# A change to a kernel

A Trainium2 kernel in raw Bass. Each change is traced through the code before it is run; then its result is given, and at the end why.

## The kernel

This version passes the check below. Parts that the changes do not touch are left out, as marked.

~~~python
import concourse.bass as bass
from concourse import mybir
from contextlib import ExitStack
N, E = 500, 16500
D, DE0, DE1 = 256, 128, 64
H0, KH = 64, 32
HEADS, C = 8, 32
EPS = 1e-5
P = 128
NB, NP = 4, 125
A = 2
STEPS = -(-E // (P * A * 2))
GR = 2 * STEPS
CH = GR * A
# ... lines 15 to 20 left out
WIN = 6
# ... lines 22 to 31 left out
XW = KI * WIN
CS = CH * WIN
ROUNDS = -(-N // WIN)
# ... lines 35 to 41 stand in the diff
F = mybir.dt.float32
FR = mybir.dt.float32r
I32 = mybir.dt.int32
ALU = mybir.AluOpType
ACT = mybir.ActivationFunctionType
AX = mybir.AxisListType.X
class Chain:
    def __init__(self, eng, sem):
        self.eng, self.sem, self.n = eng, sem, 0
# ... lines 51 to 54 left out
    def wait(self):
        self.eng.wait_ge(self.sem, self.n)
    def link(self, ins):
        self(ins)
# ... lines 59 to 82 stand in the diff
    ch.link(nc.vector.tensor_scalar(tmp, tmp, -0.5, 1.5, ALU.mult, ALU.add))
    ch.link(nc.vector.tensor_tensor(rs, rs, tmp, ALU.mult))
def build(nc, a, out):
    mtab = nc.dram_tensor("mtab", [N, 2 * H0], F, kind="Internal").ap()
    qtab = nc.dram_tensor("qtab", [N, D], F, kind="Internal").ap()
    ktab = nc.dram_tensor("ktab", [N + WIN1, 2 * D], F, kind="Internal").ap()
# ... lines 89 to 92 left out
    lo_i_d = nc.dram_tensor("lo_i_d", [CH], I32, kind="Internal").ap()
    lo_d = nc.dram_tensor("lo_d", [CH], F, kind="Internal").ap()
    span_d = nc.dram_tensor("span_d", [CH], F, kind="Internal").ap()
    node_d = nc.dram_tensor("node_d", [CS], F, kind="Internal").ap()
    ctx = ExitStack()
    with ctx:
        def sb(name, shape, dt=F, c=ctx):
            return c.enter_context(nc.sbuf_tensor(name, shape, dt))
# ... lines 101 to 105 left out
        s.ps = [psum[:, i, :] for i in range(8)]
        s.ident = sb("ident", [P, P])
        s.xres = sb("xres", [NP, NB, D])
# ... lines 109 to 114 left out
        s.lo_i = sb("lo_i", [1, CH], I32)
        s.start = sb("start", [1, CH], I32)
        s.node = sb("node", [PC, NPC])
        s.wn = sb("wn", [P, STEPS])
        s.wn0 = sb("wn0", [P, STEPS])
        s.iota_n = sb("iota_n", [P, N])
        s.iota_w = sb("iota_w", [P, WIN])
# ... lines 122 to 128 stand in the diff
        s.T0 = sb("T0", [KI, H0])
        stage_nodes0(nc, a, s, mtab, lo_d, lo_i_d, span_d, node_d, src_d, dst_d, ktab, vtab)
        stage_edges0(nc, a, s, mtab, eh_d)
        s.QT = sb("QT", [NP, NB, 2, D], FR)
# ... lines 133 to 145 left out
def stage_nodes0(nc, a, s, mtab, lo_d, lo_i_d, span_d, node_d, src_d, dst_d, ktab, vtab):
    with ExitStack() as ctx:
        def sb(name, shape, dt=F):
# ... lines 149 to 174 stand in the diff
        drf = sb("drf", [STEPS, C4, P])
        srf = sb("srf", [STEPS, C4, P])
        lo = sb("lo", [STEPS, C4])
        lo_i = sb("lo_ii", [STEPS, C4], I32)
        lox = sb("lox", [STEPS, C4, R1])
        hi = sb("hi", [STEPS, C4])
        span = sb("span", [STEPS, C4])
        nodes = sb("nodes", [STEPS, C4, WIN])
        lob = sb("lob", [P, CH])
        dst_i = sb("dst_i", [P, CH], I32)
        spans = sb("spans", [1, CH])
# ... lines 186 to 190 left out
        zero = sb("zero_rows", [WIN1, 2 * D])
        lox_ready = sem("lox_ready")
        wn_done = sem("wn_done")
# ... lines 194 to 199 stand in the diff
        edge_in = sem("edge_in")
# ... lines 201 to 238 stand in the diff
            act.dma_start(s.kw1[:, :], a["kw1"]).then_inc(edge_in, 16)
            act.dma_start(s.kb1[:, :], a["kb1"]).then_inc(edge_in, 16)
# ... lines 241 to 264 stand in the diff
            ch(nc.gpsimd.memset(s.ident[:, :], 0.0))
            ch(nc.gpsimd.iota(s.iota_n[:, :], pattern=[[1, N]], base=0, channel_multiplier=0, allow_small_or_imprecise_dtypes=True))
            ch(nc.gpsimd.iota(s.iota_w[:, :], pattern=[[1, WIN]], base=0, channel_multiplier=0, allow_small_or_imprecise_dtypes=True))
# ... lines 268 to 273 stand in the diff
        @block.vector
# ... lines 275 to 280 stand in the diff
            nc.vector.tensor_copy(srf[:, :, :], sr[:, :, :]).then_inc(rows_ready, 1)
            ch.wait()
            ch(nc.vector.tensor_reduce(lo[:, :], drf[:, :, :], AX, ALU.min))
            ch.link(nc.vector.tensor_reduce(hi[:, :], drf[:, :, :], AX, ALU.max))
            ch(nc.vector.tensor_copy(lo_i[:, :], lo[:, :]))
            ch(nc.vector.tensor_tensor(span[:, :], hi[:, :], lo[:, :], ALU.subtract))
# ... lines 287 to 324 stand in the diff
            ve.wait_ge(wn_done, 1)
            ch(nc.vector.tensor_scalar(s.wn[:, :], s.ps[3][:, 0:STEPS], slot[:, :], None, ALU.add))
            ch(nc.vector.tensor_scalar(s.wn0[:, :], s.ps[3][:, 0:STEPS], slot[:, :], None, ALU.add))
            ve.wait_ge(win_in, 64)
            ch(nc.vector.tensor_copy(s.start[:, :], s.lo_i[:, :]))
            ch(nc.vector.tensor_tensor(s.dl[:, :], s.dl[:, :], lob[:, :], ALU.subtract))
            ch.link(nc.vector.tensor_reduce(span1[:, :], spans[:, :], AX, ALU.max))
            for win, rounds in ((WIN, s.rounds), (WIN1, s.rounds1)):
                ch.link(nc.vector.tensor_scalar(over[:, :], s.iota_n[0:1, 0:ROUNDS], float(win), float(win), ALU.mult, ALU.add))
# ... lines 334 to 365 stand in the diff
            return ctx.enter_context(nc.sbuf_tensor(name, shape, dt))
        def sem(name):
            return ctx.enter_context(nc.semaphore(name))
# ... lines 369 to 379 left out
        X = each(sb, "X", [P, A, 2, KI, WIN], FR)
# ... lines 381 to 403 left out
        ut_kept = sem("ut_kept")
        u_done = sem("u_done")
        u_kept = sem("u_kept")
# ... lines 407 to 412 stand in the diff
        FREE = BUF0
        LOADS = sum(SEGMENTS[1:])
        YW = XW + WIN
        def rounds(eng):
# ... lines 417 to 422 stand in the diff
            def store(r, t, u):
                g = t * BUF0 + u
                sp.wait_ge(eh_ready, r * GR + g + (FREE + 1))
                sp.dma_start(eh_d[:, ds(g, 1), :].rearrange("p g e -> p (g e)"), eh[u][:, :].bitcast(F)).then_inc(eh_out[u], 16)
            with sp.Fori(0, rounds(sp)) as r:
# ... lines 428 to 438 left out
                    store(r, STEPS0 - 1, u)
                for u in range(BUF0):
                    sp.wait_ge(eh_out[u], (r + 1) * (16 * STEPS0))
# ... lines 442 to 447 stand in the diff
                        g = t * BUF0 + u
                        pl.wait_ge(idx_ready, r * GR + g + 1)
                        for c in range(A):
                            pl.wait_ge(bt_done, (r * GR + g) * A + c + 1)
                            pl.sem_inc(waited, 1)
                            pl.indirect_dma_start(mg[u][:, c, :].bitcast(F), None, mtab, bass.IndirectOffsetOnAxis(idx[u][:, c:c + 1], 0))\
                              .then_inc(mg_in[u][c], 16)
        @block.tensor
        def _(pe):
# ... lines 457 to 460 left out
            def hidden(r, t, u):
# ... lines 462 to 464 left out
                nc.tensor.matmul(s.ps[3 + u][0:KH, 0:GE], s.kw1[:, :], ea[u][:, 0, :], start=True, stop=True).then_inc(hidT_done, 1)
# ... lines 466 to 489 left out
            def columns(v):
                return slice(SEG_START[v] * STEP_COLS, SEG_START[v + 1] * STEP_COLS)
# ... lines 492 to 546 left out
        def _(act):
# ... lines 548 to 554 left out
            def prepare(r, t, u):
# ... lines 556 to 558 left out
                nc.scalar.activation(hidT[u][:, :], s.ps[3 + u][0:KH, 0:GE], ACT.Relu, bias=s.kb1[:, :]).then_inc(hidT_kept, 1)
# ... lines 560 to 562 left out
                nc.scalar.activation(hi[u][DE1:P, :].bitcast(FR), ea[u][DE1:P, 1, :], ACT.Copy).then_inc(hi_ready, 1)
            def keep(r, t, u):
# ... lines 565 to 569 left out
                nc.scalar.activation(CT[:, ds(at, A * WIN)].rearrange("p (c w) -> p c w", c=A),
                                     s.ps[u][0:KI, 0:A * YW].rearrange("p (c y) -> p c y", c=A)[:, :, XW:YW], ACT.Copy).then_inc(bt_kept, 1)
# ... lines 572 to 577 left out
            def keep_UT(r, v):
                act.wait_ge(ut_done, r * SEGS + (v + 1))
                nc.scalar.activation(UT[:, SEG_START[v] * STEP_COLS:SEG_START[v + 1] * STEP_COLS], s.ps[6][0:H0, 0:SEGMENTS[v] * STEP_COLS],
                                     ACT.Copy).then_inc(ut_kept, 1)
# ... lines 582 to 586 left out
            with act.Fori(0, rounds(act)) as r:
# ... lines 588 to 607 left out
                nc.scalar.activation(U[:, 0, :, :].rearrange("p a j -> p (a j)"), s.ps[7][0:PC, 0:NPC * H0], ACT.Copy).then_inc(u_kept, 1)
# ... lines 609 to 611 left out
        def _(ve):
            ve.sem_inc(eh_ready, FREE)
            ve.sem_inc(wh_ready, FREE)
            with ve.Fori(0, rounds(ve)) as r:
                with ve.Fori(0, STEPS0) as t:
                    for u in range(BUF0):
# ... lines 618 to 624 left out
                        nc.vector.tensor_tensor(wh[u][:, :, 0:KH], s.ps[3 + u][:, GE:GE + A * KH].rearrange("p (a i) -> p a i", a=A),
                                                s.w[:, ds(g * A, A)].unsqueeze(2).to_broadcast([P, A, KH]), ALU.mult).then_inc(wh_ready, 1)
                        ve.wait_ge(wh_ready, n + (FREE + 1))
                        nc.vector.tensor_copy(wp[u][:, 0, :, :].bitcast(FR), wh[u][:, :, :]).then_inc(wp_ready, 1)
                        ve.wait_ge(hi_ready, n + 1)
                        nc.vector.tensor_tensor(eh[u][DE1:P, :], ea[u][DE1:P, 1, :], hi[u][DE1:P, :], ALU.subtract).then_inc(eh_ready, 1)
                        ve.wait_ge(wp_ready, n * 2 + 1)
                        nc.vector.tensor_tensor(wp[u][:, 1, :, :].bitcast(FR), wh[u][:, :, :], wp[u][:, 0, :, :], ALU.subtract).then_inc(wp_ready, 1)
                        ve.wait_ge(wp_ready, n * 2 + 2)
                        for c in range(A):
                            nc.vector.tensor_tensor(X[u][:, c, :, :, :], wp[u][:, :, c, :].unsqueeze(3).to_broadcast([P, 2, KI, WIN]),
                                                    mask[u][:, c, :].unsqueeze(1).unsqueeze(1).to_broadcast([P, 2, KI, WIN]),
                                                    ALU.mult).then_inc(x_ready, 1)
# ... lines 638 to 641 left out
                nc.vector.tensor_tensor(U[:, 1, :, :].rearrange("p a j -> p (a j)"), s.ps[7][0:PC, 0:NPC * H0],
                                        U[:, 0, :, :].rearrange("p a j -> p (a j)").bitcast(F), ALU.subtract).then_inc(u_kept, 1)
# ... lines 644 to 647 left out
                nc.vector.tensor_tensor(s.updT[:, :], s.ps[6][0:H0, 0:N], s.updT[:, :], ALU.add).then_inc(round_done, 1)
                ve.wait_ge(round_done, r + 1)
def stage_nodes1(nc, a, s, qtab, ktab, src_d, dst_d):
    with ExitStack() as ctx:
        def sb(name, shape, dt=F):
# ... lines 653 to 665 stand in the diff
        kf = sb("kf", [NP, NB, D])
        hi_ready = sem("k_hi_ready")
        sum_ready = sem("k_sum_ready")
        q_ready = sem("q_ready")
        updR = sb("updR", [H0, N])
        w_in = sem("w_in")
        vec_in = sem("vec1_in")
        upd_ready = sem("upd_ready")
        out0_done = sem("out0_done")
        h_ready = sem("h1_ready")
        hT_done = sem("h1T_done")
        hT_ready = sem("h1T_ready")
        qkv_done = sem("qkv_done")
        k_ready = sem("k_ready")
        We = sb("We", [P, D])
# ... lines 681 to 690 stand in the diff
            sp.dma_start(vec[:, :, :].rearrange("p a d -> p (a d)"), a["vecs1"].to_broadcast([NP, len(VECS1) * D])).then_inc(vec_in, 16)
            for i, n in enumerate(("Wk", "Wq", "Wv")):
                sp.dma_start(W[:, :, i, :], a[n].rearrange("(k p) j -> p k j", p=P)).then_inc(w_in, 16)
# ... lines 694 to 696 left out
            for c in range(2 * A):
                sp.dma_start(s.dstb[c * R1:(c + 1) * R1, :, :], chunks[c:c + 1, :, :].to_broadcast([R1, STEPS, P])).then_inc(rows_in, 16)
            sp.dma_start(s.srcb[:, :, :], src_d.rearrange("(t c e) -> c t e", c=2 * A, e=P)[2 * A - 1:2 * A, :, :].to_broadcast([NP, STEPS, P])).then_inc(rows_in, 16)
            sp.wait_ge(rows_in, 16 * (2 * A + 1))
            sp.wait_ge(k_ready, 1)
            sp.dma_start(ktab[0:N, :].rearrange("(b p) d -> p b d", p=NP), s.kparts[:, :, :, :].rearrange("p b h d -> p b (h d)")).then_inc(s.k_out, 16)
            sp.wait_ge(q_ready, 1)
# ... lines 704 to 715 stand in the diff
            act.activation(s.vf[:, :, :].rearrange("p (a b) d -> p a (b d)", a=2), s.psum[0:NP, 0:2, :], ACT.Copy)
        @block.tensor
        def _(pe):
            pe.wait_ge(upd_ready, 1)
            for b in range(NB):
                last = nc.tensor.matmul(s.ps[b // 2][0:NP, (b % 2) * D:(b % 2 + 1) * D], updR[:, b * NP:(b + 1) * NP], s.w2s[:, :],
                                        start=True, stop=True)
            last.then_inc(out0_done, 1)
# ... lines 724 to 730 stand in the diff
            for i in range(3):
# ... lines 732 to 738 stand in the diff
        def _(ve):
            ch = Chain(ve, dve)
            nv = {n: vec[:, i, :] for i, n in enumerate(VECS1)}
            ve.wait_ge(vec_in, 16)
            ch.link(nc.vector.tensor_tensor(kb[:, :], nv["bk"], nv["be"], ALU.add))
            ve.wait_ge(out0_done, 1)
            for b in range(2):
# ... lines 746 to 752 stand in the diff
            nc.vector.tensor_copy(s.Wp[:, 0, :], We[:, :]).then_inc(wh_ready, 1)
            nc.vector.memset(s.alpha[:, :, :], 0.0)
            ve.wait_ge(wh_ready, 1)
            nc.vector.tensor_tensor(s.Wp[:, 1, :], We[:, :], s.Wp[:, 0, :].bitcast(F), ALU.subtract)
            def with_bias(i, bias, to, ready):
                ve.wait_ge(qkv_done, i + 1)
                nc.vector.tensor_tensor(to.rearrange("p (a b) d -> p a b d", a=2), s.psum[0:NP, (4, 6)[i]:(6, 8)[i], :].rearrange("p a (b d) -> p a b d", b=2),
                                        bias.unsqueeze(1).unsqueeze(1).to_broadcast([NP, 2, 2, D]), ALU.add).then_inc(ready, 1)
            with_bias(0, kb[:, :], kf[:, :, :], sum_ready)
            ve.wait_ge(hi_ready, 1)
            nc.vector.tensor_tensor(s.kparts[:, :, 1, :].bitcast(FR), kf[:, :, :], s.kparts[:, :, 0, :], ALU.subtract).then_inc(k_ready, 1)
# ... lines 764 to 767 left out
def stage_scores(nc, a, s, qtab, ktab, vtab, eh_d):
    with ExitStack() as ctx:
        def sb(name, shape, dt=F):
            return ctx.enter_context(nc.sbuf_tensor(name, shape, dt))
        def sem(name):
# ... lines 773 to 779 stand in the diff
        mt = each(sb, "mt", PAIRS, [P, P], FR)
        vb = sb("vb", [NP, NB, D])
        vparts = sb("vparts", [NP, NB, 2, D])
        ohT = each(sb, "ohT", PE_PAIRS, [NP, NB, P], FR)
# ... lines 784 to 790 left out
        v_out = sem("v_out")
# ... lines 792 to 811 left out
        def window(eng, t, u, c, ready=None):
            first = eng.value_load(s.start[0:1, ds((t * BUF1 + u) * A + c, 1)], min_val=0, max_val=N)
            if ready is not None:
                eng.wait_ge(key_done, ready)
# ... lines 816 to 819 left out
        def _(sp):
            sp.wait_ge(s.k_out, 16)
            with sp.Fori(0, rounds(sp)) as r:
                with sp.Fori(0, STEPS1) as t:
                    for v in range(PAIRS):
                        g = t * BUF1 + 2 * v
                        sp.wait_ge(key_done, past(r * GR + g + 1, BUF1))
                        sp.dma_start(eh[v][:, :, :].bitcast(F), eh_d[:, ds(g, 2), :]).then_inc(eh_in[v], 16)
# ... lines 828 to 831 left out
        def _(pl):
            nc.gpsimd.tensor_tensor(vb[:, :, :], s.vf[:, :, :], s.bv[:, :].unsqueeze(1).to_broadcast([NP, NB, D]), ALU.add).then_inc(vb_ready, 1)
            pl.wait_ge(s.q_out, 16)
            with pl.Fori(0, rounds(pl)) as r:
                with pl.Fori(0, STEPS1) as t:
                    for u in range(BUF1):
                        g = t * BUF1 + u
                        pl.wait_ge(pr_ready, past(r * GR + g, BUF1))
                        pl.wait_ge(idx_ready, r * GR + g + 1)
                        pl.sem_inc(waited, 1)
# ... lines 842 to 845 left out
            pl.wait_ge(v_hi_ready, 1)
            nc.gpsimd.tensor_tensor(vparts[:, :, 1, :].bitcast(FR), vb[:, :, :], vparts[:, :, 0, :], ALU.subtract).then_inc(v_ready, 1)
            pl.wait_ge(v_ready, 1)
            pl.dma_start(vtab[0:N, :].rearrange("(b p) d -> p b d", p=NP), vparts[:, :, :, :].rearrange("p b h d -> p b (h d)")).then_inc(v_out, 16)
            pl.wait_ge(v_out, 16)
        @block.scalar
        def _(act):
# ... lines 853 to 859 left out
            def keep_queries(r, t, u):
                g = t * BUF1 + u
                act.wait_ge(q_done, (r * STEPS1 + t) * PE_PAIRS + (u // 2 + PE_PAIRS + 1))
                act.wait_ge(pr_ready, past(r * GR + g, BUF1))
                nc.scalar.activation(qg[u][:, A - 1, :], s.ps[6 + u // 2][:, 0:D], ACT.Copy).then_inc(q_kept, 1)
# ... lines 865 to 871 left out
            act.sem_inc(q_kept, PE_PAIRS)
            act.wait_ge(vb_ready, 1)
            act.activation(vparts[:, :, 0, :].bitcast(FR), vb[:, :, :], ACT.Copy).then_inc(v_hi_ready, 1)
# ... lines 875 to 886 left out
        def _(pe):
            pe.sem_inc(key_done, FREE)
            pe.sem_inc(q_done, PE_PAIRS)
# ... lines 890 to 919 left out
        def _(ve):
# ... lines 921 to 927 left out
            def one_hot(r, t, v):
                ve.wait_ge(q_done, (r * STEPS1 + t) * PE_PAIRS + v + 1)
                nc.vector.tensor_tensor(ohT[v][:, :, :], s.srcb[:, ds(t * PAIRS + v, 1), :].to_broadcast([NP, NB, P]),
                                        s.nodeid[:, :].unsqueeze(2).to_broadcast([NP, NB, P]), ALU.is_equal).then_inc(oh_ready, 1)
            def scores(r, t, u):
                g = t * BUF1 + u
                if (u, A - 1) in PE_Q:
                    ve.wait_ge(qg_in[u], (r * STEPS1 + t) * (16 * (A - 1)) + 16 * (A - 1))
                    ve.wait_ge(q_kept, (r * STEPS1 + t) * PE_PAIRS + (u // 2 + PE_PAIRS + 1))
# ... lines 937 to 940 left out
                nc.vector.tensor_tensor(pr[u % 2][:, :, :], s.psum[:, u % BANKS * A:(u % BANKS + 1) * A, 0:D], qg[u][:, :, :], ALU.mult).then_inc(pr_ready, 1)
            def add(r, t, u):
                g = t * BUF1 + u
                ve.wait_ge(pr_ready, past(r * GR + g, 0))
                nc.vector.tensor_reduce(part_sum[:, ds(g * A, A), :].rearrange("p a h -> p (a h)"),
                                        pr[u % 2][:, :, :].rearrange("p a (h c) -> p (a h) c", c=C), AX, ALU.add).then_inc(alpha_done, 1)
# ... lines 947 to 970 left out
def stage_values(nc, a, s, vtab, out):
    with ExitStack() as ctx:
        def sb(name, shape, dt=F):
            return ctx.enter_context(nc.sbuf_tensor(name, shape, dt))
        def sem(name):
            return ctx.enter_context(nc.semaphore(name))
# ... lines 977 to 1048 left out
        def _(pl):
            part = s.alpha[:, first_pad:, :]
            nc.gpsimd.affine_select(out=part, in_=part, compare_op=ALU.is_ge, fill=-3.0e38, base=E - 1 - first_pad * P,
                                    pattern=[[-P, CH - first_pad], [0, HEADS]], channel_multiplier=-1).then_inc(masked, 1)
            pl.wait_ge(pm_ready, 1)
            nc.gpsimd.partition_all_reduce(am[:, :], pm[:, :], P, bass.bass_isa.ReduceOp.max).then_inc(am_ready, 1)
            pl.sem_inc(pl_ready, FREE)
            with pl.Fori(0, rounds(pl)) as r:
                with pl.Fori(0, STEPS1) as t:
                    for u in range(BUF1):
                        n = r * GR + t * BUF1 + u
                        b = u % BANKS
                        pl.wait_ge(ph_ready, past(n, 0))
                        pl.wait_ge(sum_done, past(n, BANKS))
                        nc.gpsimd.tensor_tensor(pl_[b][:, :, :], pv[b][:, :, :], ph[b][:, :, :].bitcast(F), ALU.subtract).then_inc(pl_ready, 1)
            pl.wait_ge(sm_ready, 1)
            nc.gpsimd.partition_all_reduce(pm[:, :], sm[:, :], P, bass.bass_isa.ReduceOp.add).then_inc(total_ready, 1)
        @block.scalar
        def _(act):
            act.sem_inc(ph_ready, FREE)
            act.wait_ge(shifted, 1)
            act.activation(s.alpha[:, :, :], s.alpha[:, :, :], ACT.Exp, scale=float(C) ** -0.5).then_inc(exp_done, 1)
            AHEAD = BUF1 - 2
            def step(r, t, last=False):
                for u in range(BUF1):
# ... lines 1074 to 1081 left out
                    nc.scalar.activation(ph[b][:, :, :], pv[b][:, :, :], ACT.Copy).then_inc(ph_ready, 1)
# ... lines 1083 to 1093 left out
            for h in range(2):
                act.activation(outT[:, h, :], s.ps[6 + h][:, 0:N], ACT.Copy).then_inc(outT_kept, 1)
        @block.tensor
        def _(pe):
# ... lines 1098 to 1111 left out
            def add(r, t, u):
                n = r * GR + t * BUF1 + u
                pe.wait_ge(oh_ready, n + 1)
                for part, ready in ((ph, ph_ready), (pl_, pl_ready)):
                    pe.wait_ge(ready, past(n, 0))
# ... lines 1117 to 1141 left out
        def _(ve):
            ve.sem_inc(pv_ready, FREE)
            nc.vector.tensor_copy(s.wn[:, :], s.wn0[:, :]).then_inc(restored_wn, 1)
            nc.vector.tensor_copy(s.start[:, :], s.lo_i[:, :]).then_inc(restored, 1)
            nc.vector.memset(zero[:, :].bitcast(F), 0.0).then_inc(zero_ready, 1)
# ... lines 1147 to 1150 left out
            def weigh(r, t, u):
# ... lines 1152 to 1155 left out
                nc.vector.tensor_tensor(pv[b][:, :, :].rearrange("p a (h c) -> p a h c", c=C),
                                        s.psum[:, b * A:(b + 1) * A, 0:D].rearrange("p a (h c) -> p a h c", c=C),
                                        s.alpha[:, ds(g * A, A), :].unsqueeze(3).to_broadcast([P, A, HEADS, C]),
                                        ALU.mult).then_inc(pv_ready, 1)
# ... lines 1160 to 1177 left out
            nc.vector.tensor_reduce(pm[:, :], by_head, AX, ALU.max).then_inc(pm_ready, 1)
            ve.wait_ge(am_ready, 1)
            nc.vector.tensor_tensor(s.alpha[:, :, :], s.alpha[:, :, :], am[:, :].unsqueeze(1).to_broadcast([P, CH, HEADS]),
                                    ALU.subtract).then_inc(shifted, 1)
            ve.wait_ge(exp_done, 1)
            with ve.Fori(0, rounds(ve)) as r:
# ... lines 1184 to 1186 left out
                nc.vector.tensor_scalar(s.wn[:, :], s.wn[:, :], float(WIN1), None, ALU.add).then_inc(wn_ready, 1)
                nc.vector.tensor_scalar(s.start[:, :], s.start[:, :], float(WIN1), float(N), ALU.add, ALU.min).then_inc(round_done, 1)
# ... lines 1189 to 1192 left out
            nc.vector.tensor_reduce(sm[:, :], by_head, AX, ALU.add).then_inc(sm_ready, 1)
# ... lines 1194 to 1197 left out
            nc.vector.tensor_tensor(scaled[:, :, :].rearrange("p b (h c) -> p b h c", c=C),
                                    s.psum[0:NP, 0:NB, 0:D].rearrange("p b (h c) -> p b h c", c=C),
                                    rsum[0:NP, :].unsqueeze(1).unsqueeze(3).to_broadcast([NP, NB, HEADS, C]), ALU.mult).then_inc(scaled_ready, 1)
            ve.wait_ge(scaled_ready, 1)
            nc.vector.tensor_tensor(res[:, :, :], scaled[:, :, :], s.xres[:, :, :], ALU.add).then_inc(res_ready, 1)
def kernel(**inputs):
# ... lines 1204 to 1206 left out
    x = {k: np.ascontiguousarray(v) for k, v in inputs.items()}
    l0 = {k[7:]: v for k, v in x.items() if k.startswith("L0_gnn_")}
    l1 = {k[7:]: v for k, v in x.items() if k.startswith("L1_gnn_")}
    def padded(v, fill):
# ... lines 1211 to 1216 stand in the diff
    rows = np.concatenate([kw2, kb2])
    ea128 = padded(x["edge_attr_128"].T, 0).reshape(P, GR, GE)
    ea64 = padded(x["edge_attr_64"].T, 0).reshape(DE1, GR, GE)
    arrays = {
# ... lines 1221 to 1223 left out
        "src_rows": src.reshape(STEPS, 2 * A, P),
        "dst_rows": dst.reshape(STEPS, 2 * A, P),
        "w_pc": per_chunk(padded(x["edge_weight"], 0)),
# ... lines 1227 to 1234 stand in the diff
        "Wq": l1["Wq"], "Wk": l1["Wk"], "Wv": l1["Wv"], "We": l1["We"],
    }
    nc = bacc.Bacc("TRN2", target_bir_lowering=False, num_devices=1)
    aps = {n: nc.dram_tensor(f"in_{n}", v.shape, mybir.dt.from_np(v.dtype), kind="ExternalInput").ap() for n, v in arrays.items()}
    out = nc.dram_tensor("out", [N, D], F, kind="ExternalOutput").ap()
# ... lines 1240 to 1242 left out
~~~

## The check

Each version is built for the chip and then run in the instruction-level simulator with its race detector on. The run must end, and the outputs must be finite and agree with the reference within bounds. A version can fail by a data race, a semaphore race, a deadlock, NaN or inf, wrong values, a read of memory that it has not written, or a refusal by the build. The simulator fills memory that was never written with NaN and refuses most reads of bytes that still belong to an earlier tile.

## Change 1, to the kernel above

~~~diff
--- before.py
+++ after.py
@@ -35,7 +35,8 @@
 STEP_COLS = BUF0 * A * WIN
 PC = 99
 NPC = CS // PC
-VECS0 = ["g_in", "be_in", "m_in", "v_in", "g_out", "be_out", "m_out", "v_out", "b2"]
+VECS0 = ["g_out", "be_out", "m_out", "v_out", "b2"]
+NORMS = 4
 VECS1 = ["bq", "bk", "bv", "be", "bias"]
 assert N == NB * NP and max(SEGMENTS) * STEP_COLS <= 512 and CS % PC == 0 and BUF0 * STEPS0 == GR and A * (XW + WIN) <= 512
 assert all((n - 1) * ips < KI for n, ips in zip(SEGMENTS, IPS))
@@ -59,24 +60,21 @@
         self.wait()
 def ds(start, size):
     return bass.ds(start, size)
-def normalised(nc, eng, ch, sqrt_in, sqrt_done, tiles, xin, hout, n, ready=None):
-    mean, var, rs, tmp, sq = tiles
-    ch.link(nc.vector.tensor_reduce(mean[:, :], xin[:, :, :], AX, ALU.add))
-    ch.link(nc.vector.tensor_scalar(mean[:, :], mean[:, :], 1.0 / D, None, ALU.mult))
-    ch.link(nc.vector.tensor_tensor(hout[:, :, :], xin[:, :, :], mean[:, :].unsqueeze(2).to_broadcast([NP, NB, D]), ALU.subtract))
-    ch.link(nc.vector.tensor_tensor(sq[:, :, :], hout[:, :, :], hout[:, :, :], ALU.mult))
-    ch.link(nc.vector.tensor_reduce(var[:, :], sq[:, :, :], AX, ALU.add))
-    nc.vector.tensor_scalar(var[:, :], var[:, :], 1.0 / D, EPS, ALU.mult, ALU.add).then_inc(sqrt_in, 1)
+def layer_norm(nc, eng, ch, sqrt_in, sqrt_done, n, tiles, xin, hout):
+    stats, mv, v, rs, tmp = tiles
+    for b in range(NB):
+        ch(nc.vector.bn_stats(stats[:, b, :], xin[:, b, :]))
+    ch.wait()
+    for b in range(NB):
+        ch(nc.vector.bn_aggr(mv[:, b, :], stats[:, b, :]))
+    ch.wait()
+    nc.vector.tensor_scalar(v[:, :], mv[:, :, 1], EPS, None, ALU.add).then_inc(sqrt_in, 1)
     eng.wait_ge(sqrt_done, n)
-    rsqrt_refined(nc, ch, rs[:, :], var[:, :], tmp[:, :])
-    ch.link(nc.vector.tensor_tensor(hout[:, :, :], hout[:, :, :], rs[:, :].unsqueeze(2).to_broadcast([NP, NB, D]), ALU.mult))
-    last = nc.vector.tensor_scalar(hout[:, :, :], hout[:, :, :], 0.0, None, ALU.max)
-    if ready is None:
-        ch.link(last)
-    else:
-        last.then_inc(ready, 1)
-def rsqrt_refined(nc, ch, rs, v, tmp):
-    ch.wait()
+    rsqrt(nc, ch, rs[:, :], v[:, :], tmp[:, :])
+    for b in range(NB):
+        last = nc.vector.tensor_scalar(hout[:, b, :], xin[:, b, :], mv[:, b, 0:1], rs[:, b:b + 1], ALU.subtract, ALU.mult)
+    return last
+def rsqrt(nc, ch, rs, v, tmp):
     ch.link(nc.vector.reciprocal(rs, rs))
     ch.link(nc.vector.tensor_tensor(tmp, rs, rs, ALU.mult))
     ch.link(nc.vector.tensor_tensor(tmp, tmp, v, ALU.mult))
@@ -122,7 +120,9 @@
         s.nodeid = sb("nodeid", [NP, NB])
         s.updT = sb("updT", [H0, N])
         s.w2s = sb("w2s", [H0, D])
-        s.upd_ab = sb("upd_ab", [H0, 2])
+        s.scale = sb("scale", [P, NORMS])
+        s.shift = sb("shift", [P, NORMS])
+        s.Mt = sb("Mt", [NP, NB, 2 * H0], FR)
         s.kb1 = sb("kb1", [KH, 1])
         s.kw1 = sb("kw1", [P, KH])
         s.T = sb("T", [P, KI, H0])
@@ -149,26 +149,20 @@
             return ctx.enter_context(nc.sbuf_tensor(name, shape, dt))
         def sem(name):
             return ctx.enter_context(nc.semaphore(name))
-        s.mean = sb("mean0", [NP, NB])
-        s.var = sb("var0", [NP, NB])
-        s.rs = sb("rs0", [NP, NB])
-        s.tmp4 = sb("tmp40", [NP, NB])
-        s.h = sb("h0", [NP, NB, D])
-        s.sq = sb("sq0", [NP, NB, D])
-        s.hT = sb("hT0", [P, 2, NB, NP])
+        tiles = (sb("stats0", [NP, NB, 6]), sb("mv0", [NP, NB, 2]), sb("var0", [NP, NB]), sb("rs0", [NP, NB]), sb("tmp0", [NP, NB]))
+        h = sb("h0", [NP, NB, D])
+        hT = sb("hT0", [P, 2, NB * NP])
         vec = sb("vec0", [NP, len(VECS0), D])
-        small = sb("small", [NP, 5, H0])
-        vr = sb("vr", [NP, 2 * D + H0])
-        vv = sb("vv", [NP, 2 * D + H0])
-        vt = sb("vt", [NP, 2 * D + H0])
-        cin = sb("cin", [NP, D])
-        cmsg = sb("cmsg", [NP, H0])
+        cols = sb("cols", [P, 4 * NORMS + 1])
+        cv = sb("cv", [P, NORMS])
+        crs = sb("crs", [P, NORMS])
+        ctmp = sb("ctmp", [P, NORMS])
+        vr = sb("vr", [NP, D])
+        vv = sb("vv", [NP, D])
+        vt = sb("vt", [NP, D])
+        cout = sb("cout", [NP, D])
         w1 = sb("w1", [P, 2, H0])
-        ones1 = sb("ones1", [1, P])
-        up = sb("up", [H0, 4])
-        upt = sb("upt", [H0, 4])
-        Mf = sb("Mf", [NP, NB, H0])
-        Mt = sb("Mt", [NP, NB, 2 * H0], FR)
+        MT = sb("MT", [H0, NB * NP])
         C4 = 2 * A
         dr = sb("dr", [STEPS, C4, P], I32)
         sr = sb("sr", [STEPS, C4, P], I32)
@@ -194,6 +188,8 @@
         rows_ready = sem("rows_ready")
         rows_out = sem("rows_out")
         x_in = sem("x_in")
+        cols_in = sem("cols_in")
+        cols_ready = sem("cols_ready")
         vec_in = sem("vec_in")
         dst_in = sem("dst_in")
         weights_in = sem("weights_in")
@@ -201,38 +197,44 @@
         win_out = sem("win_out")
         win_in = sem("win_in")
         win_ready = sem("win_ready")
-        m_out = sem("m_out")
-        m_ready = sem("m_ready")
         dve = sem("dve_done")
         pool = sem("pool_done")
-        sqrt_in = sem("sqrt_in")
-        sqrt_done = sem("sqrt_done")
         h_ready = sem("h_ready")
         hT_done = sem("hT_done")
         hT_ready = sem("hT_ready")
         mm_done = sem("mm_done")
+        MT_ready = sem("MT_ready")
+        M_done = sem("M_done")
+        sqrt_in = sem("sqrt_in")
+        sqrt_done = sem("sqrt_done")
         block = ctx.enter_context(nc.Block())
         @block.sync
         def _(sp):
-            sp.dma_start(s.h[:, :, :], a["x"].rearrange("(b p) d -> p b d", p=NP)).then_inc(x_in, 16)
-            sp.dma_start(vec[:, :, :].rearrange("p a d -> p (a d)"), a["vecs0"].to_broadcast([NP, len(VECS0) * D])).then_inc(vec_in, 16)
-            sp.dma_start(small[:, :, :].rearrange("p a d -> p (a d)"), a["msg_vecs"].to_broadcast([NP, 5 * H0])).then_inc(vec_in, 16)
-            sp.dma_start(up[:, :], a["upd_vecs"]).then_inc(vec_in, 16)
+            sp.dma_start(s.xres[:, :, :], a["x"].rearrange("(b p) d -> p b d", p=NP)).then_inc(x_in, 16)
             sp.dma_start(w1[:, :, :], a["w1"].rearrange("(k p) j -> p k j", p=P)).then_inc(weights_in, 16)
             sp.dma_start(s.w2s[:, :], a["w2"]).then_inc(weights_in, 16)
+            sp.dma_start(vec[:, :, :].rearrange("p a d -> p (a d)"), a["vecs0"].to_broadcast([NP, len(VECS0) * D])).then_inc(vec_in, 16)
             sp.dma_start(s.w[:, :], a["w_pc"]).then_inc(edge_in, 16)
+            sp.wait_ge(win_ready, 1)
+            sp.dma_start(lo_d.rearrange("(g a) -> g a", a=C4), lo[:, :]).then_inc(win_out, 16)
+            sp.dma_start(lo_i_d.rearrange("(g a) -> g a", a=C4), lo_i[:, :]).then_inc(win_out, 16)
+            sp.dma_start(span_d.rearrange("(g a) -> g a", a=C4), span[:, :]).then_inc(win_out, 16)
+            sp.dma_start(node_d.rearrange("(g a) -> g a", a=C4 * WIN), nodes[:, :, :].rearrange("g a w -> g (a w)")).then_inc(win_out, 16)
+            sp.wait_ge(win_out, 64)
+            sp.dma_start(lob[:, :], lo_d.rearrange("(o c) -> o c", o=1).to_broadcast([P, CH])).then_inc(win_in, 16)
+            sp.dma_start(s.lo_i[:, :], lo_i_d.rearrange("(o c) -> o c", o=1)).then_inc(win_in, 16)
+            sp.dma_start(spans[:, :], span_d.rearrange("(o c) -> o c", o=1)).then_inc(win_in, 16)
+            sp.dma_start(s.node[:, :], node_d.rearrange("(q j) -> q j", j=NPC)).then_inc(win_in, 16)
             sp.wait_ge(rows_ready, 1)
             sp.dma_start(dst_d.rearrange("(g a) -> g a", a=C4 * P), drf[:, :, :].rearrange("g a e -> g (a e)")).then_inc(rows_out, 16)
             sp.dma_start(src_d.rearrange("(g a) -> g a", a=C4 * P), srf[:, :, :].rearrange("g a e -> g (a e)")).then_inc(rows_out, 16)
             sp.dma_start(ktab[N:, :], zero[:, :]).then_inc(rows_out, 16)
             sp.dma_start(vtab[N:, :], zero[:, :]).then_inc(rows_out, 16)
             sp.wait_ge(rows_out, 64)
-            sp.wait_ge(m_ready, 1)
-            sp.dma_start(mtab.rearrange("(b p) d -> p b d", p=NP), Mt[:, :, :].bitcast(F)).then_inc(m_out, 16)
-            sp.wait_ge(m_out, 16)
         @block.scalar
         def _(act):
             act.dma_start(dr[:, :, :], a["dst_rows"]).then_inc(dst_in, 16)
+            act.dma_start(cols[:, :], a["cols"]).then_inc(cols_in, 16)
             act.dma_start(sr[:, :, :], a["src_rows"]).then_inc(dst_in, 16)
             act.dma_start(s.src_i[:, :], a["src_pc"]).then_inc(edge_in, 16)
             act.dma_start(dst_i[:, :], a["dst_pc"]).then_inc(edge_in, 16)
@@ -241,24 +243,17 @@
             act.dma_start(s.T[0:H0, :, :], a["T"]).then_inc(edge_in, 16)
             act.dma_start(s.T[H0:P, :, :], a["T"]).then_inc(edge_in, 16)
             act.dma_start(s.T0[:, :], a["T0"]).then_inc(edge_in, 16)
-            act.wait_ge(win_ready, 1)
-            act.dma_start(lo_d.rearrange("(g a) -> g a", a=C4), lo[:, :]).then_inc(win_out, 16)
-            act.dma_start(lo_i_d.rearrange("(g a) -> g a", a=C4), lo_i[:, :]).then_inc(win_out, 16)
-            act.dma_start(span_d.rearrange("(g a) -> g a", a=C4), span[:, :]).then_inc(win_out, 16)
-            act.dma_start(node_d.rearrange("(g a) -> g a", a=C4 * WIN), nodes[:, :, :].rearrange("g a w -> g (a w)")).then_inc(win_out, 16)
-            act.wait_ge(win_out, 64)
-            act.dma_start(lob[:, :], lo_d.rearrange("(o c) -> o c", o=1).to_broadcast([P, CH])).then_inc(win_in, 16)
-            act.dma_start(s.lo_i[:, :], lo_i_d.rearrange("(o c) -> o c", o=1)).then_inc(win_in, 16)
-            act.dma_start(spans[:, :], span_d.rearrange("(o c) -> o c", o=1)).then_inc(win_in, 16)
-            act.dma_start(s.node[:, :], node_d.rearrange("(q j) -> q j", j=NPC)).then_inc(win_in, 16)
-            act.wait_ge(sqrt_in, 1)
+            for n, (to, of) in enumerate(((crs, cv), (tiles[3], tiles[2]))):
+                act.wait_ge(sqrt_in, n + 1)
+                act.activation(to[:, :], of[:, :], ACT.Sqrt).then_inc(sqrt_done, 1)
+            act.wait_ge(cols_ready, 1)
+            for k in range(2):
+                act.wait_ge(hT_done, k + 1)
+                act.activation(hT[:, k, :], s.ps[k][:, 0:N], ACT.Relu, bias=s.shift[:, k:k + 1], scale=s.scale[:, k:k + 1]).then_inc(hT_ready, 1)
+            act.wait_ge(mm_done, 1)
+            act.activation(MT[:, :], s.ps[2][0:H0, 0:N], ACT.Relu, bias=s.shift[0:H0, 2:3], scale=s.scale[0:H0, 2:3]).then_inc(MT_ready, 1)
+            act.wait_ge(sqrt_in, 3)
             act.activation(vr[:, :], vv[:, :], ACT.Sqrt).then_inc(sqrt_done, 1)
-            act.activation(upt[:, 0:1], upt[:, 1:2], ACT.Sqrt).then_inc(sqrt_done, 1)
-            act.wait_ge(sqrt_in, 2)
-            act.activation(s.rs[:, :], s.var[:, :], ACT.Sqrt).then_inc(sqrt_done, 1)
-            act.wait_ge(hT_done, 2)
-            for k in range(2):
-                act.activation(s.hT[:, k, :, :].rearrange("p b n -> p (b n)"), s.ps[k][:, 0:N], ACT.Copy).then_inc(hT_ready, 1)
         @block.gpsimd
         def _(pl):
             ch = Chain(pl, pool)
@@ -268,6 +263,7 @@
             ch(nc.gpsimd.iota(s.nodeid[:, :], pattern=[[NP, NB]], base=0, channel_multiplier=1, allow_small_or_imprecise_dtypes=True))
             ch(nc.gpsimd.iota(slot_i[:, :], pattern=[[0, 1]], base=0, channel_multiplier=1))
             ch(nc.gpsimd.memset(zero[:, :], 0.0))
+            nc.gpsimd.memset(s.updT[:, :], 0.0)
             ch.wait()
             ch(nc.gpsimd.affine_select(out=s.ident[:, :], in_=s.ident[:, :], compare_op=ALU.not_equal, fill=1.0,
                                        base=0, pattern=[[-1, P]], channel_multiplier=1))
@@ -275,6 +271,7 @@
         def _(ve):
             ch = Chain(ve, dve)
             nv = {n: vec[:, i, :] for i, n in enumerate(VECS0)}
+            g, be, m, v = (cols[:, i * NORMS:(i + 1) * NORMS] for i in range(4))
             ve.wait_ge(dst_in, 32)
             ve.wait_ge(pool, 6)
             ch(nc.vector.tensor_copy(drf[:, :, :], dr[:, :, :]))
@@ -287,38 +284,23 @@
             nc.vector.tensor_tensor(nodes[:, :, :], lo[:, :].unsqueeze(2).to_broadcast([STEPS, C4, WIN]),
                                     s.iota_w[0:STEPS, :].unsqueeze(1).to_broadcast([STEPS, C4, WIN]), ALU.add).then_inc(win_ready, 1)
             nc.vector.tensor_copy(lox[:, :, :], lo[:, :].unsqueeze(2).to_broadcast([STEPS, C4, R1])).then_inc(lox_ready, 1)
+            ve.wait_ge(cols_in, 16)
+            ch(nc.vector.tensor_tensor(m[:, 2:3], m[:, 2:3], cols[:, 4 * NORMS:], ALU.subtract))
+            nc.vector.tensor_scalar(cv[:, :], v, EPS, None, ALU.add).then_inc(sqrt_in, 1)
+            ve.wait_ge(sqrt_done, 1)
+            ch.wait()
+            rsqrt(nc, ch, crs[:, :], cv[:, :], ctmp[:, :])
+            ch.link(nc.vector.tensor_tensor(s.scale[:, :], g, crs[:, :], ALU.mult))
+            ch.link(nc.vector.tensor_tensor(ctmp[:, :], m, s.scale[:, :], ALU.mult))
+            nc.vector.tensor_tensor(s.shift[:, :], be, ctmp[:, :], ALU.subtract).then_inc(cols_ready, 1)
+            ve.wait_ge(x_in, 16)
+            ch.link(layer_norm(nc, ve, ch, sqrt_in, sqrt_done, 2, tiles, s.xres, h))
+            for k in range(2):
+                nc.vector.tensor_scalar(h[:, :, k * P:(k + 1) * P], h[:, :, k * P:(k + 1) * P], 0.0, None, ALU.max).then_inc(h_ready, 1)
+            ve.wait_ge(vec_in, 16)
+            nc.vector.tensor_scalar(vv[:, :], nv["v_out"], EPS, None, ALU.add).then_inc(sqrt_in, 1)
             ch.link(nc.vector.tensor_scalar(slot_i[:, :], slot_i[:, :], R1 - 1, 1, ALU.bitwise_and, ALU.logical_shift_right))
             ch(nc.vector.tensor_copy(slot[:, :], slot_i[:, :]))
-            ve.wait_ge(vec_in, 48)
-            ch(nc.vector.tensor_scalar(vv[:, 0:D], nv["v_in"], EPS, None, ALU.add))
-            ch(nc.vector.tensor_scalar(vv[:, D:2 * D], nv["v_out"], EPS, None, ALU.add))
-            ch(nc.vector.tensor_scalar(vv[:, 2 * D:], small[:, 3, :], EPS, None, ALU.add))
-            nc.vector.tensor_scalar(upt[:, 1:2], up[:, 3:4], EPS, None, ALU.add).then_inc(sqrt_in, 1)
-            ve.wait_ge(x_in, 16)
-            ch.link(nc.vector.tensor_copy(s.xres[:, :, :], s.h[:, :, :]))
-            normalised(nc, ve, ch, sqrt_in, sqrt_done, (s.mean, s.var, s.rs, s.tmp4, s.sq), s.xres, s.h, 3)
-            rsqrt_refined(nc, ch, vr[:, :], vv[:, :], vt[:, :])
-            rsqrt_refined(nc, ch, upt[:, 0:1], upt[:, 1:2], upt[:, 2:3])
-            ch.link(nc.vector.tensor_tensor(vr[:, 0:D], vr[:, 0:D], nv["g_in"], ALU.mult))
-            ch.link(nc.vector.tensor_tensor(cin[:, :], nv["m_in"], vr[:, 0:D], ALU.mult))
-            ch.link(nc.vector.tensor_tensor(cin[:, :], nv["be_in"], cin[:, :], ALU.subtract))
-            ch.link(nc.vector.tensor_tensor(s.h[:, :, :], s.h[:, :, :], vr[:, 0:D].unsqueeze(1).to_broadcast([NP, NB, D]), ALU.mult))
-            ch.link(nc.vector.tensor_tensor(s.h[:, :, :], s.h[:, :, :], cin[:, :].unsqueeze(1).to_broadcast([NP, NB, D]), ALU.add))
-            nc.vector.tensor_scalar(s.h[:, :, :], s.h[:, :, :], 0.0, None, ALU.max).then_inc(h_ready, 1)
-            ch.link(nc.vector.tensor_tensor(vr[:, 2 * D:], vr[:, 2 * D:], small[:, 0, :], ALU.mult))
-            ch.link(nc.vector.tensor_tensor(cmsg[:, :], small[:, 4, :], small[:, 2, :], ALU.subtract))
-            ch.link(nc.vector.tensor_tensor(cmsg[:, :], cmsg[:, :], vr[:, 2 * D:], ALU.mult))
-            ch.link(nc.vector.tensor_tensor(cmsg[:, :], cmsg[:, :], small[:, 1, :], ALU.add))
-            ve.wait_ge(weights_in, 32)
-            ch.link(nc.vector.tensor_tensor(vr[:, D:2 * D], vr[:, D:2 * D], nv["g_out"], ALU.mult))
-            ch(nc.vector.tensor_tensor(s.w2s[:, :], s.w2s[:, :], vr[0:H0, D:2 * D], ALU.mult))
-            ch.link(nc.vector.tensor_tensor(cin[:, :], nv["b2"], nv["m_out"], ALU.subtract))
-            ch.link(nc.vector.tensor_tensor(cin[:, :], cin[:, :], vr[:, D:2 * D], ALU.mult))
-            ch.link(nc.vector.tensor_tensor(cin[:, :], cin[:, :], nv["be_out"], ALU.add))
-            ch(nc.vector.tensor_tensor(s.xres[:, :, :], s.xres[:, :, :], cin[:, :].unsqueeze(1).to_broadcast([NP, NB, D]), ALU.add))
-            ch.link(nc.vector.tensor_tensor(s.upd_ab[:, 0:1], upt[:, 0:1], up[:, 0:1], ALU.mult))
-            ch.link(nc.vector.tensor_tensor(upt[:, 3:4], up[:, 2:3], s.upd_ab[:, 0:1], ALU.mult))
-            ch(nc.vector.tensor_tensor(s.upd_ab[:, 1:2], up[:, 1:2], upt[:, 3:4], ALU.subtract))
             ve.wait_ge(edge_in, 16 * 8)
             ch(nc.vector.tensor_copy(s.src_f[:, :], s.src_i[:, :]))
             ch.link(nc.vector.tensor_copy(s.dl[:, :], dst_i[:, :]))
@@ -334,32 +316,38 @@
                 ch.link(nc.vector.tensor_scalar(over[:, :], over[:, :], span1[:, :], None, ALU.is_le))
                 ch.link(nc.vector.tensor_reduce(count[:, :], over[:, :], AX, ALU.add))
                 ch.link(nc.vector.tensor_copy(rounds[:, :], count[:, :]))
-            ch(nc.vector.memset(s.updT[:, :], 0.0))
-            ve.wait_ge(mm_done, 1)
-            ch.link(nc.vector.tensor_tensor(Mf[:, :, :], s.ps[2][0:NP, 0:NB * H0].rearrange("p (b j) -> p b j", j=H0),
-                                            vr[:, 2 * D:].unsqueeze(1).to_broadcast([NP, NB, H0]), ALU.mult))
-            ch.link(nc.vector.tensor_tensor(Mf[:, :, :], Mf[:, :, :],
-                                            cmsg[:, :].unsqueeze(1).to_broadcast([NP, NB, H0]), ALU.add))
-            ch.link(nc.vector.tensor_scalar(Mf[:, :, :], Mf[:, :, :], 0.0, None, ALU.max))
-            ch.link(nc.vector.tensor_copy(Mt[:, :, 0:H0], Mf[:, :, :]))
-            nc.vector.tensor_tensor(Mt[:, :, H0:], Mf[:, :, :], Mt[:, :, 0:H0].bitcast(F), ALU.subtract).then_inc(m_ready, 1)
+            ve.wait_ge(M_done, 1)
+            M = s.ps[4][0:NP, 0:NB * H0].rearrange("p (b j) -> p b j", j=H0)
+            ch.link(nc.vector.tensor_copy(s.Mt[:, :, 0:H0], M))
+            nc.vector.tensor_tensor(s.Mt[:, :, H0:], M, s.Mt[:, :, 0:H0].bitcast(F), ALU.subtract)
+            ve.wait_ge(sqrt_done, 3)
+            rsqrt(nc, ch, vr[:, :], vv[:, :], vt[:, :])
+            ve.wait_ge(weights_in, 32)
+            ch.link(nc.vector.tensor_tensor(vr[:, :], vr[:, :], nv["g_out"], ALU.mult))
+            ch(nc.vector.tensor_tensor(s.w2s[:, :], s.w2s[:, :], vr[0:H0, :], ALU.mult))
+            ch.link(nc.vector.tensor_tensor(cout[:, :], nv["b2"], nv["m_out"], ALU.subtract))
+            ch.link(nc.vector.tensor_tensor(cout[:, :], cout[:, :], vr[:, :], ALU.mult))
+            ch.link(nc.vector.tensor_tensor(cout[:, :], cout[:, :], nv["be_out"], ALU.add))
+            ch(nc.vector.tensor_tensor(s.xres[:, :, :], s.xres[:, :, :], cout[:, :].unsqueeze(1).to_broadcast([NP, NB, D]), ALU.add))
         @block.tensor
         def _(pe):
             pe.wait_ge(pool, 7)
             pe.wait_ge(lox_ready, 1)
             nc.tensor.transpose(s.ps[3][:, 0:STEPS], lox[:, :, :].rearrange("g a r -> g (a r)"), s.ident[0:STEPS, 0:STEPS]).then_inc(wn_done, 1)
-            pe.wait_ge(h_ready, 1)
             for k in range(2):
+                pe.wait_ge(h_ready, k + 1)
                 for b in range(NB):
-                    last = nc.tensor.transpose(s.ps[k][:, b * NP:(b + 1) * NP], s.h[:, b, k * P:(k + 1) * P], s.ident[0:NP, 0:NP])
+                    last = nc.tensor.transpose(s.ps[k][:, b * NP:(b + 1) * NP], h[:, b, k * P:(k + 1) * P], s.ident[0:NP, 0:NP])
                 last.then_inc(hT_done, 1)
             pe.wait_ge(weights_in, 32)
-            pe.wait_ge(hT_ready, 2)
+            for k in range(2):
+                pe.wait_ge(hT_ready, k + 1)
+                last = nc.tensor.matmul(s.ps[2][0:H0, 0:N], w1[:, k, :], hT[:, k, :], start=(k == 0), stop=(k == 1))
+            last.then_inc(mm_done, 1)
+            pe.wait_ge(MT_ready, 1)
             for b in range(NB):
-                for k in range(2):
-                    last = nc.tensor.matmul(s.ps[2][0:NP, b * H0:(b + 1) * H0], s.hT[:, k, b, :], w1[:, k, :],
-                                            start=(k == 0), stop=(k == 1))
-            last.then_inc(mm_done, 1)
+                last = nc.tensor.transpose(s.ps[4][0:NP, b * H0:(b + 1) * H0], MT[:, b * NP:(b + 1) * NP], s.ident[0:H0, 0:H0])
+            last.then_inc(M_done, 1)
 def stage_edges0(nc, a, s, mtab, eh_d):
     with ExitStack() as ctx:
         def sb(name, shape, dt=F):
@@ -407,6 +395,7 @@
         sel_ready = sem("sel_ready")
         upd_done = sem("upd_done")
         round_done = sem("round_done")
+        m_out = sem("m_out")
         waited = sem("waited0")
         waited_act = sem("waited0_act")
         block = ctx.enter_context(nc.Block())
@@ -417,6 +406,7 @@
             return eng.value_load(s.rounds[0:1, 0:1], min_val=0, max_val=ROUNDS - 1) + 1
         @block.sync
         def _(sp):
+            sp.dma_start(mtab.rearrange("(b p) d -> p b d", p=NP), s.Mt[:, :, :].bitcast(F)).then_inc(m_out, 16)
             def load(t, u):
                 g = t * BUF0 + u
                 sp.dma_start(ea[u][:, :, :].rearrange("p a e -> p (a e)"), a["ea"][:, ds(g * (2 * GE), 2 * GE)]).then_inc(ea_in[u], 16)
@@ -442,6 +432,7 @@
                 sp.wait_ge(round_done, r + 1)
         @block.gpsimd
         def _(pl):
+            pl.wait_ge(m_out, 16)
             with pl.Fori(0, rounds(pl)) as r:
                 with pl.Fori(0, STEPS0) as t:
                     for u in range(BUF0):
@@ -653,13 +644,9 @@
             return ctx.enter_context(nc.sbuf_tensor(name, shape, dt))
         def sem(name):
             return ctx.enter_context(nc.semaphore(name))
-        s.mean = sb("mean1", [NP, NB])
-        s.var = sb("var1", [NP, NB])
-        s.rs = sb("rs1", [NP, NB])
-        s.tmp4 = sb("tmp41", [NP, NB])
-        s.h = sb("h1", [NP, NB, D])
-        s.sq = sb("sq1", [NP, NB, D])
-        s.hT = sb("hT1", [P, 2, NB, NP])
+        tiles = (sb("stats1", [NP, NB, 6]), sb("mv1", [NP, NB, 2]), sb("var1", [NP, NB]), sb("rs1", [NP, NB]), sb("tmp1", [NP, NB]))
+        h = sb("h1", [NP, NB, D])
+        hT = sb("hT1", [P, 2, NB, NP])
         vec = sb("vec1", [NP, len(VECS1), D])
         W = sb("Wqkv", [P, 2, 3, D])
         kb = sb("kb", [NP, D])
@@ -681,10 +668,9 @@
         we_in = sem("we_in")
         wh_ready = sem("we_hi_ready")
         rows_in = sem("rows1_in")
-        aggr = sem("aggr1_done")
-        dve = sem("dve_done1")
         sqrt_in = sem("sqrt1_in")
         sqrt_done = sem("sqrt1_done")
+        dve = sem("dve_done1")
         block = ctx.enter_context(nc.Block())
         @block.sync
         def _(sp):
@@ -704,12 +690,12 @@
             sp.dma_start(qtab.rearrange("(b p) d -> p b d", p=NP), s.qf[:, :, :]).then_inc(s.q_out, 16)
         @block.scalar
         def _(act):
-            act.activation(updR[:, :], s.updT[:, :], ACT.Relu, bias=s.upd_ab[:, 1:2], scale=s.upd_ab[:, 0:1]).then_inc(upd_ready, 1)
+            act.activation(updR[:, :], s.updT[:, :], ACT.Relu, bias=s.shift[0:H0, 3:4], scale=s.scale[0:H0, 3:4]).then_inc(upd_ready, 1)
             act.wait_ge(sqrt_in, 1)
-            act.activation(s.rs[:, :], s.var[:, :], ACT.Sqrt).then_inc(sqrt_done, 1)
-            act.wait_ge(hT_done, 2)
+            act.activation(tiles[3][:, :], tiles[2][:, :], ACT.Sqrt).then_inc(sqrt_done, 1)
             for k in range(2):
-                act.activation(s.hT[:, k, :, :].rearrange("p b n -> p (b n)"), s.ps[2 + k][:, 0:N], ACT.Copy).then_inc(hT_ready, 1)
+                act.wait_ge(hT_done, k + 1)
+                act.activation(hT[:, k, :, :].rearrange("p b n -> p (b n)"), s.ps[2 + k][:, 0:N], ACT.Relu).then_inc(hT_ready, 1)
             act.wait_ge(sum_ready, 1)
             act.activation(s.kparts[:, :, 0, :].bitcast(FR), kf[:, :, :], ACT.Copy).then_inc(hi_ready, 1)
             act.wait_ge(qkv_done, 3)
@@ -724,7 +710,7 @@
             pe.wait_ge(h_ready, 1)
             for k in range(2):
                 for b in range(NB):
-                    last = nc.tensor.transpose(s.ps[2 + k][:, b * NP:(b + 1) * NP], s.h[:, b, k * P:(k + 1) * P], s.ident[0:NP, 0:NP])
+                    last = nc.tensor.transpose(s.ps[2 + k][:, b * NP:(b + 1) * NP], h[:, b, k * P:(k + 1) * P], s.ident[0:NP, 0:NP])
                 last.then_inc(hT_done, 1)
             pe.wait_ge(hT_ready, 2)
             pe.wait_ge(w_in, 48)
@@ -732,7 +718,7 @@
                 for b in range(NB):
                     bank = s.ps[(4, 6, 0)[i] + b // 2]
                     for k in range(2):
-                        last = nc.tensor.matmul(bank[0:NP, (b % 2) * D:(b % 2 + 1) * D], s.hT[:, k, b, :], W[:, k, i, :],
+                        last = nc.tensor.matmul(bank[0:NP, (b % 2) * D:(b % 2 + 1) * D], hT[:, k, b, :], W[:, k, i, :],
                                                 start=(k == 0), stop=(k == 1))
                 last.then_inc(qkv_done, 1)
         @block.vector
@@ -746,7 +732,8 @@
                 ch(nc.vector.tensor_tensor(s.xres[:, 2 * b:2 * b + 2, :], s.ps[b][0:NP, :].rearrange("p (b d) -> p b d", b=2),
                                            s.xres[:, 2 * b:2 * b + 2, :], ALU.add))
             ch.wait()
-            normalised(nc, ve, ch, sqrt_in, sqrt_done, (s.mean, s.var, s.rs, s.tmp4, s.sq), s.xres, s.h, 1, h_ready)
+            layer_norm(nc, ve, ch, sqrt_in, sqrt_done, 1, tiles, s.xres, h).then_inc(h_ready, 1)
+            ve.wait_ge(h_ready, 1)
             ch.link(nc.vector.tensor_tensor(s.xres[:, :, :], s.xres[:, :, :], nv["bias"].unsqueeze(1).to_broadcast([NP, NB, D]), ALU.add))
             nc.vector.tensor_copy(s.bv[:, :], nv["bv"])
             ve.wait_ge(we_in, 32)
@@ -773,7 +760,7 @@
             return ctx.enter_context(nc.semaphore(name))
         def each(f, name, n, *args):
             return [f(f"{name}{u}", *args) for u in range(n)]
-        PE_PAIRS = 2
+        PE_PAIRS = 1
         PE_Q = [(2 * v + 1, A - 1) for v in range(PE_PAIRS)]
         eh = each(sb, "eh1", PAIRS, [P, 2, GE], FR)
         kw = each(sb, "kwin", PAIRS, [P, D], FR)
@@ -1211,6 +1198,10 @@
         return np.pad(v, [(0, 0)] * (v.ndim - 1) + [(0, EP - E)], constant_values=fill)
     def per_chunk(v):
         return np.ascontiguousarray(v.reshape(CH, P).T)
+    def tall(v):
+        return np.pad(v, (0, P - len(v)))
+    def columns(k):
+        return [l0[f"{k}_in"][:P], l0[f"{k}_in"][P:], tall(l0[f"{k}_msg"]), tall(l0[f"{k}_upd"])]
     src, dst = padded(x["src"], 0), padded(x["dst"], N - 1)
     kw2 = l0["kw2"].reshape(KH, H0 + 1, H0)
     kb2 = l0["kb2"].reshape(1, H0 + 1, H0)
@@ -1227,8 +1218,7 @@
         "ea": np.ascontiguousarray(np.stack([ea128, np.concatenate([ea64, ea64])], axis=2)).reshape(P, 2 * EP),
         "vecs0": np.concatenate([l0[n] for n in VECS0]).reshape(1, -1),
         "vecs1": np.concatenate([l1[n] for n in VECS1]).reshape(1, -1),
-        "msg_vecs": np.concatenate([l0[n] for n in ("g_msg", "be_msg", "m_msg", "v_msg", "b1")]).reshape(1, -1),
-        "upd_vecs": np.ascontiguousarray(np.stack([l0[n] for n in ("g_upd", "be_upd", "m_upd", "v_upd")], axis=1)),
+        "cols": np.ascontiguousarray(np.stack([c for k in ("g", "be", "m", "v") for c in columns(k)] + [tall(l0["b1"])], axis=1)),
         "w1": l0["w1"], "w2": l0["w2"], "kw1": l0["kw1"], "kb1": l0["kb1"].reshape(KH, 1),
         "T": np.ascontiguousarray(rows[:, 1:, :].transpose(2, 0, 1)),
         "T0": np.ascontiguousarray(rows[:, 0, :]),
~~~

### Trace

1. Hunks in order.
- VECS0 shrinks to five vectors; NORMS = 4.
- `normalised` becomes `layer_norm` (bn_stats, bn_aggr); `rsqrt` loses its leading `ch.wait()`.
- Persistent `s.scale`, `s.shift`, `s.Mt` replace `s.upd_ab`.
- stage_nodes0: new buffers `cols`, `cv`, `crs`, `ctmp`, `cout`, `MT`; semaphores cols_in, cols_ready, MT_ready, M_done added, m_out and m_ready removed. Window DMAs move from ACT to SP, and x loads into `s.xres`. Banks 0, 1, 2, 3 and now 4 are used. The updT memset moves to Pool.
- stage_edges0: the mtab store and m_out arrive; Pool waits for it.
- stage_nodes1: local tiles, ReLU moved to ACT after the transpose.
- stage_scores: PE_PAIRS 2 to 1.
- kernel(): array `cols` replaces msg_vecs and upd_vecs.

2. Does the layout of `cols` match the slices? The stack goes over k in (g, be, m, v), and `columns(k)` gives four entries: in[:128], in[128:], msg, upd. That is 16 columns plus b1, so 17, and the tile is `[P, 4 * NORMS + 1]`. g is 0:4, be 4:8, m 8:12, v 12:16, b1 16. Padding rows have v = 0, so cv = 1e-5 and the root is finite. Column 2: m becomes m - b1, and shift = be - (m - b1)*scale, the old `cmsg` in another arrangement. Columns 0 and 1 act on partitions that are features 0..127 and 128..255 after the transpose, which agrees with `h[:, b, k * P:(k + 1) * P]`.

3. Is `rsqrt` without its wait safe? First use: cv increments sqrt_in to 1, ACT writes crs, sqrt_done = 1, DVE waits 1 and then `ch.wait()`. `reciprocal(rs)` reads ACT's completed result. The later read of `v` is a value ACT already read after DVE's completion increment, so it is ordered too. Second use: `v` increments sqrt_in to 2 and DVE waits sqrt_done 2. Third: vv gives 3, DVE waits 3 before reading vr. ACT's loop pairs n=0 with (crs, cv) and n=1 with (tiles[3], tiles[2]); then `act.wait_ge(sqrt_in, 3)` serves vr. Each semaphore has one incrementing engine, in order.

4. layer_norm values. Each `bn_stats` takes 256 elements into six, with four chained increments and a wait; the four `bn_aggr` are followed by `ch.wait()`. The output is mean at index 0, variance at 1. (x - mean)*rs uses two fp32 `[P,1]` scalars, legal since they share a dtype. The Trainium skill does not detail the six-element record, so the reliance is on those instructions' ordinary meaning. Only the last of four normalising writes carries an increment; the DVE is strict FIFO, so that completion stands after the three before it. In nodes0 `ch.link` waits before the in-place max.

5. PE against DVE on h: max on k=0 raises h_ready to 1, and PE transposes h[:, b, 0:128] while DVE writes h[:, :, 128:256]. Do bytes overlap? For b=1, PE reads elements 256..383 of the row; DVE writes 384..511. Disjoint for each b. k=1 waits h_ready 2.

6. PSUM. PE puts k=0 in bank 0, k=1 in bank 1. ACT reads bank 0 after hT_done 1 while PE writes bank 1: different banks, as the Trainium skill's page "PSUM — Partial Sum Buffer" requires. PE then writes bank 2, `[64, 500]` fp32 = 2000 bytes, start at k=0, stop at k=1, stationary `[128, 64]`, moving `[128, 500]`. ACT reads bank 2 after mm_done and writes MT. PE waits MT_ready, transposes `[64,125]` four times to bank 4, columns 0..255. DVE reads bank 4 after M_done, which rides on the last transpose. DVE's bank 3 read follows wn_done, with no later PE write there. The subtraction reads M from PSUM and Mt from SBUF: one PSUM input only.

7. Can the four engines lock? DVE needs dst_in (ACT issues it unwaited), pool 6, cols_in, sqrt_done 1 (ACT, after its DMAs), x_in, sqrt_done 2, vec_in 16, edge_in 128 (one SP and seven ACT loads), wn_done (PE's first transpose), win_in 64. SP waits win_ready from DVE, issued before DVE waits on anything of SP's beyond x and the vectors, whose loads come first. Then M_done: PE needs hT_ready 2 and MT_ready, and ACT needs cols_ready, already passed. No cycle. Moving the window stores ahead of the row stores leaves rows_ready independent.

8. Pool: counts are ident, iota_n, iota_w, nodeid, slot_i, zero = 6, and affine_select = 7. The updT memset has no increment, so `pool` thresholds stay right. What orders it with stage_edges0's DVE add? The boundary of the Block. That same boundary carries the unincremented `s.Mt[:, :, H0:]` write to SP's store, and the final xres and w2s writes. The printed code needs it elsewhere: `act.activation(s.vf...)` and `tensor_copy(s.bv...)` have no increment and are read by Pool in the next block. The version that passes therefore depends on a boundary that drains ACT and DVE; whether it also drains Pool is not printed, but one boundary serves every engine. A residual doubt remains.

9. DMAs issued by different engines, here SP's store and Pool's gathers, are not ordered by issue. The store of Mt to mtab increments m_out by 16, and `pl.wait_ge(m_out, 16)` stands before the loop holding the indirect gathers, the only printed readers of mtab. The DMA page, "DMA: Bandwidth & Descriptors", says the full 16 means all data has landed. In nodes0 every input load has a waiter: x_in, cols_in, vec_in, dst_in, weights_in, edge_in.

10. stage_nodes1. Old h had ReLU on DVE; now ACT applies it to `s.ps[2 + k]`, elementwise, so the result is the same. ACT reads bank 2 while PE fills bank 3. Value matmuls reuse banks 0 and 1, read by DVE before h_ready. `ve.wait_ge(h_ready, 1)` follows the last read of xres before the bias add overwrites it. Scale and shift column 3 rows 0..63 are the upd norm, equal to the old upd_ab.

11. PE_PAIRS = 1. PE_Q = [(1, 1)]. Trip n: `one_hot` v=0 waits q_done n+1, seeded 1, so the first trip passes and later ones want the previous query matmul. keep_queries with u=1 waits n + 0 + 1 + 1 = n+2, the current matmul. scores waits q_kept n+2, seeded by 1. For trip 0 that is 2, for the last the same pattern. u=3 falls out of PE_Q and must gather both chunks; the Pool and PE lines that do so are left out. Since PE_PAIRS must divide nothing and the printed formulas are all in its name, no stale constant shows.

12. Space: Mt adds 4 * 128 * 4 = 2048 bytes throughout, scale and shift 32. Scores gives back one ohT, 4 * 128 * 4 = 2048 bytes. Nodes0 and nodes1 lose sq. For edges0 and values the totals cannot be formed from printed lines; this stays the chief build risk.

13. Leftover names: s.h, s.hT, s.mean, s.rs and upd_ab appear in no surviving printed line; xres is written by DMA before x_in.

14. Weighing: no fault was followed to a failure. The riskiest new access is Pool's gather of mtab, closed by `pl.wait_ge(m_out, 16)`; next are the unincremented Mt and updT writes across the Block, then 2 KiB of SBUF. The forecast is a pass.

Verdict before the run: it passes the check (chance of passing: 79 in 100).

### Result

The version passed the check.

## Why change 1 passed

A near version failed with a data race:

~~~text
RaceCondition: Single-core race (core 0)
WRITE(xres) without proper synchronization with prior op READ(xres) which is DVE instruction #627, but this WRITE is only synchronized with DVE instructions through #626.
Prior Instruction I-2623 : DVE TensorScalarPtr wait:S[dve_done1]>=16 out=[dt.float32@h1_set:[[1024, 125], [1, 256]]] in=[dt.float32@xres_set:[[1024, 125], [1, 256]], dt.float32@mv1_set:[[8, 125], [1, 1]], dt.float32@rs1_set:[[4, 125], [1, 1]]] op0=AluOpType.subtract reverse0=False op1=AluOpType.mult reverse1=False apply_transpose=False is_tensor_scalar_addr=False is_scalar_tensor_tensor=False is_tensor_tensor_scan=False negate_second_output=False 
[cut]
~~~

From that version to this one:

~~~diff
--- before.py
+++ after.py
@@ -734,4 +734,5 @@
             ch.wait()
             layer_norm(nc, ve, ch, sqrt_in, sqrt_done, 1, tiles, s.xres, h).then_inc(h_ready, 1)
+            ve.wait_ge(h_ready, 1)
             ch.link(nc.vector.tensor_tensor(s.xres[:, :, :], s.xres[:, :, :], nv["bias"].unsqueeze(1).to_broadcast([NP, NB, D]), ALU.add))
             nc.vector.tensor_copy(s.bv[:, :], nv["bv"])
~~~

The easiest place to break was the tail of `layer_norm` in stage_nodes1. The old `normalised` read `xin` last in its subtraction, which was chained with `ch.link`; its final operations read `hout` and `rs`, not `xin`. The new final operations read `xin[:, b, :]`, which is `s.xres`, and the fourth increments `h_ready`, not the chain's semaphore. The next instruction overwrites `s.xres` with the bias add.

Without a wait, nothing the add has waited for covers those four reads. The near version's message says so: the WRITE of xres "is only synchronized with DVE instructions through #626", while the prior READ is #627, a subtract and multiply waiting `dve_done1` >= 16. That count fits the code: one for kb, two xres adds, four bn_stats, four bn_aggr, five in `rsqrt`. So #626 is the last operation of `rsqrt` and #627 the first of the four reads of xres. The passing version differs by `ve.wait_ge(h_ready, 1)`, which waits for the fourth of them and so, the engine being in order, for #627 too. That a completion wait is needed on the same engine comes from the message; the Trainium skill's VectorE page likewise says the DRAIN is no data fence, though its measured cases are reads after writes.

In stage_nodes0 the same returned instruction goes through `ch.link`, which waits at once. In both stages `rsqrt` may drop its leading wait because `sqrt_done` is waited for first.

On a chip. No chip run of this version is shown, and a pass in the simulator leaves that open.

The trace in hindsight. Step 10 decided it: it names `ve.wait_ge(h_ready, 1)` as standing between the last read of xres and the bias add. Step 14 ranked the mtab gather as riskier and left this pair out.

Step 7 is false in "beyond x and the vectors": the `win_ready` increment precedes the `x_in` and `vec_in` waits too, so before it DVE waits only on `dst_in`, `pool` and its own chain. Its no-cycle result stands.

The pass settles, for the checker, the Block boundary of step 8, the space of step 12 and the gathers of step 11. Steps 8, 11 and 12 rested partly on unprinted lines, and step 4 took the bn_stats record on its ordinary meaning.

To carry over. When a rewritten helper's last instruction newly reads its input and its increment goes to a different semaphore than the caller's chain, check that the caller waits on that semaphore before overwriting the input, even on the same engine.
